# A change to a kernel

A Trainium2 kernel in raw Bass. Each change is traced through the code before it is run; then its result is given, and at the end why.

## The inputs

The reference program's inputs, by name, type and shape:

~~~text
L0_attn_x: float32 [2, 1024, 512]
L0_attn_W_in: float32 [512, 512]
L0_attn_W_out: float32 [512, 512]
L0_attn_log_A: float32 [32, 16]
L0_attn_W_dt: float32 [32, 512]
L0_attn_b_dt: float32 [32]
L0_ffn_w1: float32 [1365, 512]
L0_ffn_w3: float32 [1365, 512]
L0_ffn_w2: float32 [512, 1365]
L1_attn_q_kernel: float32 [16, 512, 128]
L1_attn_kv_kernel: float32 [2, 8, 512, 128]
L1_attn_out_kernel: float32 [16, 128, 512]
L1_attn_q_norm_scale: float32 [128]
L1_attn_k_norm_scale: float32 [128]
L1_ffn_router_weight: float32 [8, 512]
L1_ffn_gate_up_proj: float32 [8, 704, 512]
L1_ffn_down_proj: float32 [8, 512, 352]
L1_ffn_sh_gate_w: float32 [1408, 512]
L1_ffn_sh_up_w: float32 [1408, 512]
L1_ffn_sh_down_w: float32 [512, 1408]
L1_ffn_shared_gate_w: float32 [1, 512]
~~~

## The kernel

This version passes the check below. Parts that the changes do not touch are left out, as marked.

~~~python
from contextlib import ExitStack
import concourse.bass as bass
from concourse import mybir
F32 = mybir.dt.float32
F32R = mybir.dt.float32r
ALU = mybir.AluOpType
ACT = mybir.ActivationFunctionType
AX = mybir.AxisListType
P = 128
D = 512
KD = D // P
TOK = 2048
SEQ = 1024
BLK = 512
NB = TOK // BLK
TPB = BLK // P
# ... lines 17 to 29 left out
class BlockNorm:
    def __init__(self, nc, ctx, name, sem, y, x, xT_hi, xT_lo, turned, x_src, x_dst, y_done):
        self.nc, self.s, self.name = nc, sem, name
        self.y, self.x, self.xT_hi, self.xT_lo, self.turned = y, x, xT_hi, xT_lo, turned
        self.x_src, self.x_dst, self.y_done = x_src, x_dst, y_done
        self.slots = x.shape[1] // TPB if x is not None else 0
        sb = lambda n, w: ctx.enter_context(nc.sbuf_tensor(f"{name}_{n}", [P, TPB, w], F32))
        self.st, self.mv, self.ve, self.r, self.sh = sb("st", 6), sb("mv", 2), sb("ve", 1), sb("r", 1), sb("sh", 1)
        self.st2, self.mv2, self.ve2, self.r2 = sb("st2", 6), sb("mv2", 2), sb("ve2", 1), sb("r2", 1)
        self.nhalf = sb("nhalf", 1)
    def sem(self, n):
        return self.s(f"{self.name}_{n}")
    def yt(self, b, t):
        return self.y[:, TPB * b + t, :]
    def xb(self, b):
        return self.x[:, TPB * (b % self.slots):TPB * (b % self.slots) + TPB, :]
    def x_load(self, sp, b):
        if b >= self.slots:
            sp.wait_ge(self.sem(f"x_stored{b % self.slots}"), 16 * (b // self.slots))
            if self.xT_hi is not None:
                sp.wait_ge(self.sem("x_normed"), TPB * (b - self.slots + 1))
# ... lines 51 to 57 stand in the diff
        for k in range(self.slots):
# ... lines 59 to 66 stand in the diff
            dve.bn_aggr(mv[:, t, :], st[:, t, :]).then_inc(self.sem(tag + "_mv"), 1)
        dve.wait_ge(self.sem(tag + "_mv"), TPB * (b + 1))
        dve.tensor_scalar(ve[:], mv[:, :, 1:2], LN_EPS, None, ALU.add).then_inc(self.sem(tag + "_var"), 1)
    def _rstd(self, pool, b, ve, r, tag):
        if b == 0:
            pool.wait_ge(self.sem("nhalf"), 1)
        pool.wait_ge(self.sem(tag + "_var"), b + 1)
        pool.tensor_tensor(r[:], ve[:], self.nhalf[:], ALU.pow).then_inc(self.sem(tag + "_rstd"), 1)
    def y_stats(self, dve, b):
        self.y_done(dve, b)
        self._stats(dve, b, lambda t: self.yt(b, t), self.st, self.mv, self.ve, "y")
    def y_rstd(self, pool, b):
        self._rstd(pool, b, self.ve, self.r, "y")
    def y_shift(self, dve, b):
        dve.wait_ge(self.sem("y_rstd"), b + 1)
        dve.scalar_tensor_tensor(out=self.sh[:], in0=self.mv[:, :, 0:1], scalar=-1.0, in1=self.r[:],
                                 op0=ALU.mult, op1=ALU.mult).then_inc(self.sem("y_shift"), 1)
    def y_norm(self, act, b):
        act.wait_ge(self.sem("y_shift"), b + 1)
# ... lines 86 to 101 stand in the diff
        self._rstd(pool, b, self.ve2, self.r2, "x")
    def x_norm(self, dve, b):
        dve.wait_ge(self.sem("x_rstd"), b + 1)
        for t in range(TPB):
            dve.tensor_scalar(self.yt(b, t), self.xsrc(b, t), self.mv2[:, t, 0:1], self.r2[:, t, :],
                              ALU.subtract, ALU.mult).then_inc(self.sem("x_normed"), 1)
    def turn(self, pe, b, ident, tiles=range(TPB)):
        nbank = self.turned.shape[1]
        for t in tiles:
            n = TPB * b + t
            pe.wait_ge(self.sem("x_normed"), n + 1)
            if n >= nbank:
                pe.wait_ge(self.sem("xT_lo"), n - nbank + 1)
            for c in range(KD):
                mm = pe.transpose(self.turned[:, n % nbank, P * c:P * (c + 1)], self.yt(b, t)[:, P * c:P * (c + 1)],
                                  ident[:])
            mm.then_inc(self.sem("turned"), 1)
    def _turned(self, n):
        return self.turned[:, n % self.turned.shape[1], :].rearrange("p (c t) -> p c t", c=KD)
    def hi(self, act, b, tiles=range(TPB)):
        for t in tiles:
            n = TPB * b + t
            act.wait_ge(self.sem("turned"), n + 1)
            act.activation(self.xT_hi[:, :, P * n:P * (n + 1)], self._turned(n), ACT.Copy) \
                .then_inc(self.sem("xT_hi"), 1)
    def lo(self, dve, b, tiles=range(TPB)):
        for t in tiles:
            n = TPB * b + t
            dve.wait_ge(self.sem("xT_hi"), n + 1)
            dve.tensor_tensor(self.xT_lo[:, :, P * n:P * (n + 1)], self._turned(n),
                              self.xT_hi[:, :, P * n:P * (n + 1)].bitcast(F32), ALU.subtract) \
                .then_inc(self.sem("xT_lo"), 1)
def passes(pe, out, terms):
    for i, (lhsT, rhs) in enumerate(terms):
        mm = pe.matmul(out, lhsT, rhs, start=(i == 0), stop=(i == len(terms) - 1))
    return mm
HEADS = 32
FFN1_CHUNKS = 11
def recurrence_phase(nc, io, keep):
    xT_hi, xT_lo, y, ident = keep["xT_hi"], keep["xT_lo"], keep["y"], keep["ident"]
    with ExitStack() as ctx:
        s = Sems(nc, ctx, "rec")
# ... lines 144 to 153 stand in the diff
        sel_raw, sel = sb("sel_raw", [HEADS, D]), sb("sel", [HEADS, D], F32R)
        bdt = sb("bdt", [HEADS, 1])
# ... lines 156 to 174 stand in the diff
            def x_in(b):
# ... lines 176 to 185 stand in the diff
            x_in(1)
            sp.dma_start(raw[:, 1, :], io["W_out"]).then_inc(s("W_out"), 16)
            for b in range(2, NB):
                x_in(b)
            post.x_load(sp, 0)
# ... lines 191 to 203 stand in the diff
                    post.x_load(sp, b)
            post.x_store(sp, NB - 1)
            post.stores_done(sp)
        @block.gpsimd
        def _(pool):
# ... lines 209 to 222 stand in the diff
                dve.wait_ge(s(f"x_in{b}"), 16)
                pre.x_stats(dve, b)
# ... lines 225 to 312 stand in the diff
                act.activation(relu[:], ps_dt[0:HEADS, :], ACT.Relu, bias=bdt[:]).then_inc(s("sp_step"), 1)
                act.activation(lnexp[:], ps_dt[0:HEADS, :], ACT.Abs, bias=bdt[:]).then_inc(s("sp_step"), 1)
                act.wait_ge(s("sp_step"), 3 * b + 2)
                act.activation(lnexp[:], lnexp[:], ACT.Exp, scale=-1.0).then_inc(s("sp_step"), 1)
                act.wait_ge(s("sp_step"), 3 * b + 3)
                act.activation(lnexp[:], lnexp[:], ACT.Ln, bias=1.0).then_inc(s("softplus"), 1)
                act.wait_ge(s("dt"), b + 1)
# ... lines 320 to 408 stand in the diff
GRAN = 32
CPG = 3
class Swiglu:
    def __init__(self, nc, ctx, s, name, io_gu, io_d, n_chunks, ternary, keep, x_src, x_dst, last_phase):
        self.nc, self.s, self.ternary, self.keep = nc, s, ternary, keep
# ... lines 414 to 416 left out
        self.last_phase = last_phase
        sb = lambda n, shape, dt=F32: ctx.enter_context(nc.sbuf_tensor(f"{name}_{n}", shape, dt))
        ps = lambda n, shape: ctx.enter_context(nc.psum_tensor(f"{name}_{n}", shape, F32))
# ... lines 420 to 423 left out
            self.scale = sb("scale", [P, 16])
# ... lines 425 to 432 left out
        self.norm = BlockNorm(nc, ctx, name + "_n", s, keep["y"], x, None if last_phase else keep["xT_hi"], keep["xT_lo"], self.ps_t,
                              x_src, x_dst, lambda dve, b: dve.wait_ge(s("acc"), TPB * (4 * (self.groups - 1) + b + 1)))
    def size(self, g):
# ... lines 436 to 457 left out
    def load_coef(self, sp, g, b):
# ... lines 459 to 461 left out
        src = self.io_coef
# ... lines 463 to 467 left out
    def sp_program(self, sp):
        nm = self.norm
# ... lines 470 to 534 left out
    def gu_products(self, pe, g, b, c, first):
        s, q = self.s, self.qn(g, b, c)
        slot = q % 2 if isinstance(g, int) else (CPG * b + c) % 2
        hi, lo = self.keep["xT_hi"], self.keep["xT_lo"]
# ... lines 539 to 542 left out
        bb = slice(BLK * b, BLK * (b + 1))
# ... lines 544 to 551 left out
    def d_products(self, pe, g, b, size):
# ... lines 553 to 557 left out
        for t in range(TPB):
# ... lines 559 to 561 left out
            tt = slice(P * t, P * (t + 1))
# ... lines 563 to 568 left out
    def pe_program(self, pe):
        ident = self.keep["ident"]
        def body(g, first, last):
            size = self.size(g) if last else CPG
# ... lines 573 to 596 left out
    def silu(self, act, g, b, c):
# ... lines 598 to 602 left out
        scale = self.scale[:, 6:7] if self.ternary else 1.0
# ... lines 604 to 611 left out
    def act_program(self, act):
        nm = self.norm
        def body(g, first, last):
            size = self.size(g) if last else CPG
# ... lines 616 to 663 left out
    def add_up(self, dve, g, b, first):
        s, n = self.s, NB * g + b
        for t in range(TPB):
            dve.wait_ge(s("down"), TPB * n + t + 1)
            yt = self.keep["y"][:, TPB * b + t, :]
# ... lines 669 to 672 left out
    def dve_program(self, dve):
        nm, norms = self.norm, not self.last_phase
        def body(g, first, last):
            size = self.size(g) if last else CPG
            for b in range(NB):
                for c in range(size):
# ... lines 679 to 683 left out
                    if c == 0:
# ... lines 685 to 690 left out
                        if last and b >= 1:
                            nm.y_stats(dve, b - 1)
                        if last and norms and b >= 2:
                            nm.lo(dve, b - 2, (0, 1))
                    else:
                        if c == 1 and b == 0 and not first:
                            if self.ternary:
                                self.tern_d(dve, g, size, 9 * g + 2 * size)
                            else:
                                self.wd_lo_(dve, g, size)
                        self.split_lo(dve, g, b, c - 1)
                        if c == 1 and last and b >= 1:
# ... lines 703 to 712 stand in the diff
                            if c < nsz:
                                self.tern_gu(dve, g + 1, c, 9 * g + 9 + 2 * c)
                        else:
                            self.w_lo(dve, g + 1, c)
# ... lines 717 to 724 left out
        if norms:
            nm.x_norm(dve, b - 1)
        self.add_up(dve, g, b, False)
        if norms:
# ... lines 729 to 736 stand in the diff
        nm, s = self.norm, self.s
        nm.const(pool)
        pool.memset(self.keep["y"][:, TPB * (NB - 1):TPB * NB, :], 0.0).then_inc(s("y_zero"), 1)
        def body(g, first, last):
            size = self.size(g) if last else CPG
            for b in range(NB):
                for c in range(size):
                    if last and b >= 1 and c == 1:
                        nm.y_rstd(pool, b - 1)
                    if not self.ternary:
                        q = self.qn(g, b, c)
                        slot = q % 2 if isinstance(g, int) else (CPG * b + c) % 2
                        pool.wait_ge(s("ps_read"), q + 1)
                        if c == 0:
# ... lines 751 to 760 stand in the diff
def ternary_phase(nc, io, keep):
    with ExitStack() as ctx:
        s = Sems(nc, ctx, "ffn")
        f = Swiglu(nc, ctx, s, "ffn", io["ffn_gu"], io["ffn_d"], FFN1_CHUNKS, True, keep, io["x_mid"], io["x_mid"],
# ... lines 765 to 778 left out
        def _(dve):
            dve.reduce_sum(tot[:, 0:3], keep["abs_sum"][:], AX.X).then_inc(s("tot"), 1)
# ... lines 781 to 784 left out
            dve.tensor_scalar(f.scale[:, 0:3], mean[:, 0:3], 0.5, None, ALU.mult).then_inc(s("scale"), 1)
            dve.tensor_scalar(f.scale[:, 3:6], mean[:, 0:3], -0.5, None, ALU.mult).then_inc(s("scale"), 1)
            dve.tensor_copy(f.scale[:, 6:7], mean[:, 0:1]).then_inc(s("scale"), 1)
            dve.tensor_tensor(f.scale[:, 7:8], mean[:, 1:2], mean[:, 2:3], ALU.mult).then_inc(s("scale"), 1)
# ... lines 789 to 801 left out
def experts_phase(nc, io, keep):
    NL = 10
    with ExitStack() as ctx:
# ... lines 805 to 807 left out
        sb = lambda n, shape, dt=F32: ctx.enter_context(nc.sbuf_tensor("moe_" + n, shape, dt))
# ... lines 809 to 818 left out
        ident = keep["ident"]
# ... lines 820 to 897 left out
        def _(pe):
            pe.wait_ge(s("rw_lo"), 1)
            for b in range(NB):
                bb = slice(BLK * b, BLK * (b + 1))
# ... lines 902 to 905 left out
            for t in range(NT):
                mm = pe.transpose(f.ps_t[:, 0, NL * t:NL * (t + 1)], lgT[:, P * t:P * (t + 1)], ident[0:NL, 0:NL])
            mm.then_inc(s("lg_turned"), 1)
            def turn_coefficients(pe):
                pe.wait_ge(s("wts"), 1)
                for b in range(NB):
                    if b >= 2:
                        pe.wait_ge(s("coefT"), b - 1)
                    for t in range(TPB):
                        mm = pe.transpose(f.ps_t[0:EXPERTS + 1, b % 2, P * t:P * (t + 1)], wts[:, TPB * b + t, :],
# ... lines 916 to 921 left out
WT = 3
# ... lines 923 to 926 left out
def attention_phase(nc, io, keep):
    with ExitStack() as ctx:
        s = Sems(nc, ctx, "att")
        sb = lambda n, shape, dt=F32: ctx.enter_context(nc.sbuf_tensor("att_" + n, shape, dt))
        ps = lambda n, shape: ctx.enter_context(nc.psum_tensor("att_" + n, shape, F32))
        xT_hi, xT_lo, y, ident = keep["xT_hi"], keep["xT_lo"], keep["y"], keep["ident"]
# ... lines 933 to 953 left out
        norm = BlockNorm(nc, ctx, "n", s, y, x, xT_hi, xT_lo, ps_x, io["x_mid"], io["x_mid"],
                         lambda dve, b: dve.wait_ge(s("acc"), NT * (KVH - 1) + TPB * (b + 1)))
# ... lines 956 to 1007 left out
        def _(pool):
# ... lines 1009 to 1012 left out
            def step(k, i, lagged):
# ... lines 1014 to 1020 left out
                if sc:
# ... lines 1022 to 1025 left out
                    for g in range(GRP):
                        p = pr[:, j % 2, g, WT * P - w:WT * P]
                        pool.tensor_scalar(p, p, ri[:, j % 2, g:g + 1], 1.0, ALU.mult, ALU.mult).then_inc(s("p"), 1)
                if now:
                    pool.wait_ge(s("rot"), now[1] + 1)
                    pool.tensor_tensor(rot[:, i % 2, :], rot[:, i % 2, :], rot2[:], ALU.add).then_inc(s("roped"), 1)
# ... lines 1032 to 1040 stand in the diff
            dve.wait_ge(s("tables"), 16 * 11)
            for j in range(2):
                for c in range(2):
                    t = tab[:, j, c, :, :]
                    dve.scalar_tensor_tensor(out=t, in0=t, scalar=ATTN_SCALE if j == 0 else 1.0,
                                             in1=gain[:, j, c, :].unsqueeze(1).broadcast_to([P, BT, HD]),
                                             op0=ALU.mult, op1=ALU.mult).then_inc(s("tab"), 1)
            dve.wait_ge(s("tab"), 4)
            dve.wait_ge(s("y_zero"), 1)
            def step(k, i, lagged):
# ... lines 1051 to 1056 left out
                if now and i == OUT_LAG:
                    dve.wait_ge(s("o_hi"), k + 1)
                    dve.tensor_tensor(o_lo[:], raw_o[:], o_hi[:].bitcast(F32), ALU.subtract).then_inc(s("o_lo"), 1)
# ... lines 1060 to 1123 left out
                if vv:
                    j, m = vv
                    dve.wait_ge(s("v_hi"), m + 1)
                    dve.tensor_tensor(v_lo[:, j % BT, :], qkv[:, j % 2, 3 * HD:D], v_hi[:, j % BT, :].bitcast(F32),
                                      ALU.subtract).then_inc(s("v_lo"), 1)
                pv = lagged(PV_LAG)
                if pv:
                    j, m = pv
                    dve.wait_ge(s("e_hi"), m + 1)
                    dve.tensor_tensor(e_lo[:, j % 2, :, :], ps_e[:, 0:GRP * P].rearrange("p (g t) -> p g t", g=GRP),
                                      e_hi[:, j % 2, :, :].bitcast(F32), ALU.subtract).then_inc(s("e_lo"), 1)
                out = lagged(OUT_LAG)
                if out:
                    j, m = out
                    dve.wait_ge(s("out"), m + 1)
                    dve.tensor_tensor(y[:, j, :], ps_o[:], y[:, j, :], ALU.add).then_inc(s("acc"), 1)
                for b, at in NORM_AT.items():
# ... lines 1141 to 1154 stand in the diff
        @block.scalar
        def _(act):
            def step(k, i, lagged):
                now = lagged(0)
                if now and i == 0:
                    act.wait_ge(s("raw_w"), 16 * (k + 1))
                    wait(act, "proj", NT * k)
                    for c in range(KD):
                        act.activation(w_hi[:, c, :], raw_w[:, c, :], ACT.Copy).then_inc(s("w_hi"), 1)
                if now and i == OUT_LAG:
                    act.wait_ge(s("raw_o"), 16 * (k + 1))
                    wait(act, "out", NT * k)
                    act.activation(o_hi[:], raw_o[:], ACT.Copy).then_inc(s("o_hi"), 1)
# ... lines 1168 to 1224 left out
        def _(pe):
            def project(k, i, n):
# ... lines 1227 to 1229 left out
                tt = slice(P * i, P * (i + 1))
                passes(pe, ps_x[:, 0, :], [(l[:, c, tt], r_[:, c, :]) for c in range(KD) for l, r_ in
                                           ((xT_hi, w_hi), (xT_hi, w_lo), (xT_lo, w_hi))]).then_inc(s("proj"), 1)
            def step(k, i, lagged):
# ... lines 1234 to 1237 left out
                if tn:
# ... lines 1239 to 1241 left out
                    for h in range(3):
                        mm = pe.transpose(ps_t[:, P * h:P * (h + 1)], rot[:, j % 2, P * h:P * (h + 1)], ident[:])
                    mm.then_inc(s("turned"), 1)
                sc = lagged(SCORE_LAG)
                if sc:
# ... lines 1247 to 1251 left out
                    for g in range(GRP):
                        mm = passes(pe, ps_s[:, g, 0:w], [(q_hi[:, j % 2, g, :], k_hi[:, kk]),
# ... lines 1254 to 1257 left out
                if pt:
# ... lines 1259 to 1262 left out
                    for u in range(w):
                        for g in range(GRP):
                            mm = pe.transpose(ps_pt[:, u, g, :], pr[:, j % 2, g, P * (WT - w + u):P * (WT - w + u + 1)],
# ... lines 1266 to 1294 left out
def build(nc, io):
    with ExitStack() as ctx:
        sb = lambda n, shape, dt=F32: ctx.enter_context(nc.sbuf_tensor(n, shape, dt))
        keep = {
            "ident": sb("ident", [P, P]),
            "xT_hi": sb("xT_hi", [P, KD, TOK], F32R),
            "xT_lo": sb("xT_lo", [P, KD, TOK], F32R),
            "y": sb("y", [P, NT, D]),
            "abs_sum": sb("abs_sum", [P, 3, FFN1_CHUNKS]),
# ... lines 1304 to 1308 left out
def lay_out(np, f):
    def kxm(w):
        return np.ascontiguousarray(w.T.reshape(KD, P, -1).transpose(1, 0, 2))
# ... lines 1312 to 1329 left out
    qkv = qkv.reshape(KVH, KD, P, 4 * HD).transpose(0, 2, 1, 3)
    out_w = f["L1_attn_out_kernel"].reshape(KVH, GRP, HD, D).transpose(0, 2, 1, 3)
    sel = np.zeros((HEADS, D), np.float32)
    sel[np.arange(D) // (D // HEADS), np.arange(D)] = 1.0
    half = HD // 2
    timescale = (np.float32(10000.0) ** (np.arange(0, HD, 2, dtype=np.float32) / np.float32(HD))).astype(np.float32)
    angle = (np.arange(SEQ, dtype=np.float32)[:, None] / timescale).astype(np.float32)
    cos, sin = np.cos(angle).astype(np.float32), np.sin(angle).astype(np.float32)
    by_tile = lambda a: np.ascontiguousarray(a.reshape(BT, P, HD).transpose(1, 0, 2))
    t, c = np.arange(P)[:, None], np.arange(WT * P)[None, :] - (WT - 1) * P
    mask = np.where((c <= t) & (t - c < 256), 0.0, MASKED).astype(np.float32)
# ... lines 1341 to 1347 stand in the diff
        "qkv_w": c_(qkv), "out_w": c_(out_w), "q_gain": f["L1_attn_q_norm_scale"], "k_gain": f["L1_attn_k_norm_scale"],
        "cos": by_tile(np.concatenate([cos, cos], 1)), "sin": by_tile(np.concatenate([-sin, sin], 1)), "mask": mask,
        "moe_gu": gate_up(gate, up), "moe_d": c_(down).reshape(MOE_CHUNKS, P, D), "router": kxm(router),
        "lower": c_(np.broadcast_to(np.tril(np.ones((EXPERTS, EXPERTS), np.float32), -1), (P, EXPERTS, EXPERTS))),
    }
def kernel(**inputs):
# ... lines 1354 to 1359 left out
    io = {k: nc.dram_tensor("in_" + k, a.shape, F32, kind="ExternalInput").ap() for k, a in arrays.items()}
    io["x_mid"] = nc.dram_tensor("x_mid", (TOK, D), F32, kind="Internal").ap()
    io["coef"] = nc.dram_tensor("coef", (4 * MOE_CHUNKS, TOK), F32, kind="Internal").ap()
    io["out"] = nc.dram_tensor("out_0", (TOK, D), F32, kind="ExternalOutput").ap()
# ... lines 1364 to 1366 left out
~~~

## The check

Each version is built for the chip and then run in the instruction-level simulator with its race detector on. The run must end, and the outputs must be finite and agree with the reference within bounds. A version can fail by a data race, a semaphore race, a deadlock, NaN or inf, wrong values, a read of memory that it has not written, or a refusal by the build. The simulator fills memory that was never written with NaN and refuses most reads of bytes that still belong to an earlier tile.

## Change 1, to the kernel above

~~~diff
--- before.py
+++ after.py
@@ -51,7 +51,7 @@
         sp.dma_start(self.xb(b), self.x_src[BLK * b:BLK * (b + 1), :].rearrange("(t p) d -> p t d", p=P)) \
             .then_inc(self.sem(f"x_loaded{b % self.slots}"), 16)
     def x_store(self, sp, b):
-        sp.wait_ge(self.sem("x_new"), b + 1)
+        sp.wait_ge(self.sem("x_new"), TPB * (b + 1))
         sp.dma_start(self.x_dst[BLK * b:BLK * (b + 1), :].rearrange("(t p) d -> p t d", p=P), self.xb(b)) \
             .then_inc(self.sem(f"x_stored{b % self.slots}"), 16)
     def stores_done(self, sp):
@@ -59,8 +59,10 @@
             sp.wait_ge(self.sem(f"x_stored{k}"), 16 * len(range(k, NB, self.slots)))
     def const(self, pool):
         pool.memset(self.nhalf[:], -0.5).then_inc(self.sem("nhalf"), 1)
-    def _stats(self, dve, b, src, st, mv, ve, tag):
+    def _stats(self, dve, b, src, st, mv, ve, tag, ready=None):
         for t in range(TPB):
+            if ready:
+                dve.wait_ge(self.sem(ready), TPB * b + t + 1)
             dve.bn_stats(st[:, t, :], src(t)).then_inc(self.sem(tag + "_part"), 1)
         dve.wait_ge(self.sem(tag + "_part"), TPB * (b + 1))
         for t in range(TPB):
@@ -86,16 +88,15 @@
         for t in range(TPB):
             act.activation(self.yt(b, t), self.yt(b, t), ACT.Identity, bias=self.sh[:, t, :],
                            scale=self.r[:, t, :]).then_inc(self.sem("y_normed"), 1)
-    def x_add(self, dve, b, stats=True):
-        dve.wait_ge(self.sem(f"x_loaded{b % self.slots}"), 16 * (b // self.slots + 1))
-        dve.wait_ge(self.sem("y_normed"), TPB * (b + 1))
-        dve.tensor_tensor(self.xb(b), self.xb(b), self.y[:, TPB * b:TPB * (b + 1), :], ALU.add) \
-            .then_inc(self.sem("x_new"), 1)
-        if stats:
-            dve.wait_ge(self.sem("x_new"), b + 1)
-            self.x_stats(dve, b)
+    def x_add(self, pool, b):
+        pool.wait_ge(self.sem(f"x_loaded{b % self.slots}"), 16 * (b // self.slots + 1))
+        for t in range(TPB):
+            pool.wait_ge(self.sem("y_normed"), TPB * b + t + 1)
+            pool.tensor_tensor(self.xb(b)[:, t, :], self.xb(b)[:, t, :], self.yt(b, t), ALU.add) \
+                .then_inc(self.sem("x_new"), 1)
     def x_stats(self, dve, b):
-        self._stats(dve, b, lambda t: self.xsrc(b, t), self.st2, self.mv2, self.ve2, "x")
+        self._stats(dve, b, lambda t: self.xsrc(b, t), self.st2, self.mv2, self.ve2, "x",
+                    None if self.x is None else "x_new")
     def xsrc(self, b, t):
         return self.xb(b)[:, t, :] if self.x is not None else self.yt(b, t)
     def x_rstd(self, pool, b):
@@ -144,10 +145,10 @@
         sb = lambda n, shape, dt=F32: ctx.enter_context(nc.sbuf_tensor("rec_" + n, shape, dt))
         ps = lambda n, shape: ctx.enter_context(nc.psum_tensor("rec_" + n, shape, F32))
         raw = sb("raw", [P, 2, KD * D])
+        a = sb("a", [P, KD, BLK])
         win_hi, win_lo = sb("win_hi", [P, KD, D], F32R), sb("win_lo", [P, KD, D], F32R)
         wout_hi, wout_lo = sb("wout_hi", [P, KD, D], F32R), sb("wout_lo", [P, KD, D], F32R)
         wdt_hi, wdt_lo = sb("wdt_hi", [P, KD, P], F32R), sb("wdt_lo", [P, KD, P], F32R)
-        xp_hi, xp_lo = sb("xp_hi", [P, KD, BLK], F32R), sb("xp_lo", [P, KD, BLK], F32R)
         ys_hi, ys_lo = sb("ys_hi", [P, KD, BLK], F32R), sb("ys_lo", [P, KD, BLK], F32R)
         lnexp, relu = sb("lnexp", [HEADS, BLK]), sb("relu", [HEADS, BLK])
         dt_hi, dt_lo = sb("dt_hi", [HEADS, BLK], F32R), sb("dt_lo", [HEADS, BLK], F32R)
@@ -156,19 +157,15 @@
         decay = sb("decay", [P, KD])
         carry = sb("carry", [P, KD])
         x = sb("x", [P, TPB, D])
-        absw = sb("absw", [P, 3, BLK])
-        raw_dt = absw[:, 0, :].rearrange("p (c h) -> p c h", c=KD)
-        ps_xp, ps_dt, ps_dtb = ps("ps_xp", [P, 2, BLK]), ps("ps_dt", [P, BLK]), ps("ps_dtb", [P, 2, BLK])
-        ps_out, ps_t1, ps_t2 = ps("ps_out", [P, D]), ps("ps_t1", [P, 1, D]), ps("ps_t2", [P, 1, D])
-        xp = raw[:, 0, :].rearrange("p (c t) -> p c t", c=KD)
-        a = raw[:, 1, :].rearrange("p (c t) -> p c t", c=KD)
+        absw = sb("absw", [P, 2, 3, BLK])
+        raw_dt = absw[:, 0, 0, :].rearrange("p (c h) -> p c h", c=KD)
+        ps_xp, ps_dt, ps_dtb = ps("ps_xp", [P, 2, BLK]), ps("ps_dt", [P, BLK]), ps("ps_dtb", [P, BLK])
+        ps_out, ps_t1, ps_t2 = ps("ps_out", [P, 2, D]), ps("ps_t1", [P, 1, D]), ps("ps_t2", [P, 1, D])
+        def xp(b, c):
+            return raw[:, b % 2, BLK * c:BLK * (c + 1)]
         pre = BlockNorm(nc, ctx, "pre", s, y, None, xT_hi, xT_lo, ps_t1, None, None, None)
         post = BlockNorm(nc, ctx, "post", s, y, x, xT_hi, xT_lo, ps_t2, io["x"], io["x_mid"],
                          lambda dve, b: dve.wait_ge(s("y_out"), TPB * (b + 1)))
-        def y_out(act, b):
-            for t in range(TPB):
-                act.wait_ge(s("ps_out"), TPB * b + t + 1)
-                act.activation(y[:, TPB * b + t, :], ps_out[:], ACT.Copy).then_inc(s("y_out"), 1)
         block = ctx.enter_context(nc.Block())
         @block.sync
         def _(sp):
@@ -176,10 +173,11 @@
                 sp.dma_start(y[:, TPB * b:TPB * (b + 1), :],
                              io["x"][BLK * b:BLK * (b + 1), :].rearrange("(t p) d -> p t d", p=P)) \
                     .then_inc(s(f"x_in{b}"), 16)
+            x_in(0)
             sp.dma_start(ident[:], io["ident"]).then_inc(s("ident"), 16)
-            x_in(0)
             sp.dma_start(raw[:, 0, :], io["W_in"]).then_inc(s("W_in"), 16)
             sp.dma_start(raw_dt, io["W_dt"]).then_inc(s("W_dt"), 16)
+            sp.dma_start(a[:], io["W_in_rows"]).then_inc(s("W_in_rows"), 16)
             sp.dma_start(sel_raw[:], io["sel"]).then_inc(s("small"), 16)
             sp.dma_start(bdt[:], io["b_dt"]).then_inc(s("small"), 16)
             sp.dma_start(decay[:], io["log_A"]).then_inc(s("small"), 16)
@@ -191,13 +189,13 @@
             n = 0
             for b in range(NB):
                 for _k in range(3 if b < NB - 1 else FFN1_CHUNKS - 9):
-                    if n:
-                        sp.wait_ge(s("abs_sum"), 3 * n)
-                    else:
+                    if n >= 2:
+                        sp.wait_ge(s("abs_sum"), 3 * n - 3)
+                    elif n == 0:
                         sp.wait_ge(s("wdt_lo"), 1)
-                    sp.dma_start(absw[:, 0:2, :], io["ffn_gu"][n].rearrange("p (s m) -> p s m", s=2)) \
-                        .then_inc(s("absw"), 16)
-                    sp.dma_start(absw[:, 2, :], io["ffn_d"][n]).then_inc(s("absw"), 16)
+                    sp.dma_start(absw[:, n % 2, 0:2, :], io["ffn_gu"][n].rearrange("p (s m) -> p s m", s=2)) \
+                        .then_inc(s(f"absw{n % 2}"), 16)
+                    sp.dma_start(absw[:, n % 2, 2, :], io["ffn_d"][n]).then_inc(s(f"absw{n % 2}"), 16)
                     n += 1
                 if b >= 1:
                     post.x_store(sp, b - 1)
@@ -209,14 +207,15 @@
             pre.const(pool)
             post.const(pool)
             pre.x_rstd(pool, 0)
-            for b in range(NB):
-                if b + 1 < NB:
-                    pre.x_rstd(pool, b + 1)
+            pre.x_rstd(pool, 1)
+            for b in range(NB + 1):
                 if b >= 1:
                     post.y_rstd(pool, b - 1)
+                if b + 2 < NB:
+                    pre.x_rstd(pool, b + 2)
+                if b >= 1:
+                    post.x_add(pool, b - 1)
                     post.x_rstd(pool, b - 1)
-            post.y_rstd(pool, NB - 1)
-            post.x_rstd(pool, NB - 1)
         @block.vector
         def _(dve):
             def pre_stats(b):
@@ -225,88 +224,105 @@
             def weight_lo(name, src, hi, lo):
                 dve.wait_ge(s(name + "_hi"), 1)
                 dve.tensor_tensor(lo, src, hi.bitcast(F32), ALU.subtract).then_inc(s(name + "_lo"), 1)
+            def softplus(b):
+                dve.wait_ge(s("softplus"), b + 1)
+                dve.tensor_tensor(relu[:], relu[:], lnexp[:], ALU.add).then_inc(s("dt"), 1)
+                dve.wait_ge(s("dt_hi"), b + 1)
+                dve.tensor_tensor(dt_lo[:], relu[:], dt_hi[:].bitcast(F32), ALU.subtract).then_inc(s("dt_lo"), 1)
+            def scan(b, c):
+                dve.wait_ge(s("xp"), KD * b + c + 1)
+                dve.wait_ge(s("a"), KD * b + c + 1)
+                if b % (SEQ // BLK) and c == 0:
+                    dve.wait_ge(s("carry"), b)
+                dve.tensor_tensor_scan(xp(b, c), a[:, c, :], xp(b, c),
+                                       carry[:, c:c + 1] if b % (SEQ // BLK) else 0.0, ALU.mult, ALU.add) \
+                    .then_inc(s("ys"), 1)
+            def keep_state(b):
+                dve.wait_ge(s("ys"), KD * (b + 1))
+                dve.tensor_copy(carry[:], raw[:, b % 2, :].rearrange("p (c t) -> p c t", c=KD)[:, :, BLK - 1]) \
+                    .then_inc(s("carry"), 1)
+            def split_ys(b, chunks):
+                for c in chunks:
+                    dve.wait_ge(s("ys_hi"), KD * b + c + 1)
+                    dve.tensor_tensor(ys_lo[:, c, :], xp(b, c), ys_hi[:, c, :].bitcast(F32), ALU.subtract) \
+                        .then_inc(s("ys_lo"), 1)
             pre_stats(0)
             pre.x_norm(dve, 0)
             weight_lo("win", raw[:, 0, :], win_hi[:].rearrange("p c e -> p (c e)"), win_lo[:].rearrange("p c e -> p (c e)"))
             weight_lo("wdt", raw_dt, wdt_hi[:], wdt_lo[:])
+            weight_lo("rows", a[:], ys_hi[:], ys_lo[:])
+            pre.lo(dve, 0)
             dve.wait_ge(s("small"), 48)
             dve.tensor_copy(sel[:], sel_raw[:]).then_inc(s("sel"), 1)
             dve.wait_ge(s("expA"), 1)
             dve.tensor_scalar(decay[:], decay[:], -1.0, None, ALU.mult).then_inc(s("decay"), 1)
-            pre.lo(dve, 0)
+            pre_stats(1)
+            pre.x_norm(dve, 1)
+            dve.wait_ge(s("wz_hi"), 1)
+            dve.tensor_tensor(wdt_lo[:, :, 0:HEADS], ps_dt[:, 0:P].rearrange("p (c h) -> p c h", c=KD),
+                              wdt_hi[:, :, 0:HEADS].bitcast(F32), ALU.subtract).then_inc(s("wz_lo"), 1)
+            weight_lo("wout", raw[:, 1, :], wout_hi[:].rearrange("p c e -> p (c e)"), wout_lo[:].rearrange("p c e -> p (c e)"))
+            softplus(0)
+            pre.lo(dve, 1)
+            for c in range(KD):
+                scan(0, c)
+            keep_state(0)
+            softplus(1)
             for b in range(NB):
-                if b + 1 < NB:
-                    pre_stats(b + 1)
-                for c in range(KD):
-                    dve.wait_ge(s("xp"), KD * b + c + 1)
-                    dve.tensor_tensor(xp_lo[:, c, :], xp[:, c, :], xp_hi[:, c, :].bitcast(F32), ALU.subtract) \
-                        .then_inc(s("xp_lo"), 1)
-                if b == 0:
-                    weight_lo("wout", raw[:, 1, :], wout_hi[:].rearrange("p c e -> p (c e)"), wout_lo[:].rearrange("p c e -> p (c e)"))
-                if b + 1 < NB:
-                    pre.x_norm(dve, b + 1)
-                    pre.lo(dve, b + 1)
-                dve.wait_ge(s("softplus"), b + 1)
-                dve.tensor_tensor(relu[:], relu[:], lnexp[:], ALU.add).then_inc(s("dt"), 1)
-                dve.wait_ge(s("dt_hi"), b + 1)
-                dve.tensor_tensor(dt_lo[:], relu[:], dt_hi[:].bitcast(F32), ALU.subtract).then_inc(s("dt_lo"), 1)
-                for c in range(KD):
-                    dve.wait_ge(s("a"), KD * b + c + 1)
-                    if b % (SEQ // BLK) and c == 0:
-                        dve.wait_ge(s("carry"), b)
-                    dve.tensor_tensor_scan(xp[:, c, :], a[:, c, :], xp[:, c, :],
-                                           carry[:, c:c + 1] if b % (SEQ // BLK) else 0.0, ALU.mult, ALU.add) \
-                        .then_inc(s("ys"), 1)
-                dve.wait_ge(s("ys"), KD * (b + 1))
-                dve.tensor_copy(carry[:], xp[:, :, BLK - 1]).then_inc(s("carry"), 1)
-                for c in range(KD):
-                    dve.wait_ge(s("ys_hi"), KD * b + c + 1)
-                    dve.tensor_tensor(ys_lo[:, c, :], xp[:, c, :], ys_hi[:, c, :].bitcast(F32), ALU.subtract) \
-                        .then_inc(s("ys_lo"), 1)
-                if b >= 2:
-                    post.lo(dve, b - 2)
                 if b >= 1:
                     post.y_stats(dve, b - 1)
+                split_ys(b, (0, 1))
+                if b >= 1:
                     post.y_shift(dve, b - 1)
-                    post.x_add(dve, b - 1)
+                split_ys(b, (2, 3))
+                if b + 2 < NB:
+                    pre_stats(b + 2)
+                    pre.x_norm(dve, b + 2)
+                if b + 1 < NB:
+                    scan(b + 1, 0)
+                    scan(b + 1, 1)
+                if b >= 1:
+                    post.x_stats(dve, b - 1)
+                if b + 1 < NB:
+                    scan(b + 1, 2)
+                    scan(b + 1, 3)
+                    keep_state(b + 1)
+                if b >= 1:
                     post.x_norm(dve, b - 1)
-            post.lo(dve, NB - 2)
+                if b + 2 < NB:
+                    pre.lo(dve, b + 2)
+                    softplus(b + 2)
+                if b >= 1:
+                    post.lo(dve, b - 1)
             post.y_stats(dve, NB - 1)
             post.y_shift(dve, NB - 1)
-            post.x_add(dve, NB - 1)
+            post.x_stats(dve, NB - 1)
             post.x_norm(dve, NB - 1)
             post.lo(dve, NB - 1)
         @block.scalar
         def _(act):
-            def abs_sums(n):
-                act.wait_ge(s("absw"), 32 * (n + 1))
+            chunk = [0]
+            def abs_sums():
+                n = chunk[0]
+                if n == FFN1_CHUNKS:
+                    return
+                chunk[0] += 1
+                act.wait_ge(s(f"absw{n % 2}"), 32 * (n // 2 + 1))
                 for w in range(3):
-                    act.activation(absw[:, w, :], absw[:, w, :], ACT.Abs,
+                    act.activation(absw[:, n % 2, w, :], absw[:, n % 2, w, :], ACT.Abs,
                                    accum_out=keep["abs_sum"][:, w, n:n + 1]).then_inc(s("abs_sum"), 1)
-            act.wait_ge(s("W_in"), 16)
-            act.activation(win_hi[:].rearrange("p c e -> p (c e)"), raw[:, 0, :], ACT.Copy).then_inc(s("win_hi"), 1)
-            act.wait_ge(s("W_dt"), 16)
-            act.activation(wdt_hi[:], raw_dt, ACT.Copy).then_inc(s("wdt_hi"), 1)
-            act.wait_ge(s("small"), 48)
-            act.activation(decay[:], decay[:], ACT.Exp).then_inc(s("expA"), 1)
-            pre.hi(act, 0)
-            act.wait_ge(s("W_out"), 16)
-            act.activation(wout_hi[:].rearrange("p c e -> p (c e)"), raw[:, 1, :], ACT.Copy).then_inc(s("wout_hi"), 1)
-            n = 0
-            for b in range(NB):
-                for c in range(KD):
-                    q = KD * b + c
-                    act.wait_ge(s("ps_xp"), q + 1)
-                    if b == 0 and c == 0:
-                        act.wait_ge(s("win_lo"), 1)
-                    if b >= 1:
-                        act.wait_ge(s("ps_dt"), b)
-                        act.wait_ge(s("ys_lo"), KD * (b - 1) + c + 1)
-                        act.wait_ge(s("carry"), b)
-                    act.activation(xp_hi[:, c, :], ps_xp[:, q % 2, :], ACT.Copy).then_inc(s("xp_hi"), 1)
-                    act.activation(xp[:, c, :], ps_xp[:, q % 2, :], ACT.Copy).then_inc(s("xp"), 1)
-                if b + 1 < NB:
-                    pre.hi(act, b + 1)
+            def xp_out(b, c):
+                q = KD * b + c
+                act.wait_ge(s("ps_xp"), q + 1)
+                if b == 0 and c == 0:
+                    act.wait_ge(s("win_lo"), 1)
+                if b == 1 and c == 0:
+                    act.wait_ge(s("wout_lo"), 1)
+                if b >= 2:
+                    act.wait_ge(s("ys_lo"), KD * (b - 2) + c + 1)
+                    act.wait_ge(s("carry"), b - 1)
+                act.activation(xp(b, c), ps_xp[:, q % 2, :], ACT.Copy).then_inc(s("xp"), 1)
+            def softplus(b):
                 act.wait_ge(s("ps_dt"), b + 1)
                 if b >= 1:
                     act.wait_ge(s("dt_lo"), b)
@@ -320,89 +336,159 @@
                 if b >= 1:
                     act.wait_ge(s("ps_dtb"), KD * b)
                 act.activation(dt_hi[:], relu[:], ACT.Copy).then_inc(s("dt_hi"), 1)
-                if b >= 1:
-                    y_out(act, b - 1)
-                for c in range(KD):
-                    q = KD * b + c
-                    act.wait_ge(s("ps_dtb"), q + 1)
-                    if q == 0:
-                        act.wait_ge(s("decay"), 1)
-                        act.wait_ge(s("wout_lo"), 1)
-                    if b >= 1 and c == 0:
-                        act.wait_ge(s("ys"), KD * b)
-                    act.activation(a[:, c, :], ps_dtb[:, q % 2, :], ACT.Exp, scale=decay[:, c:c + 1]) \
-                        .then_inc(s("a"), 1)
+            def decays(b, c):
+                q = KD * b + c
+                act.wait_ge(s("ps_dtb"), q + 1)
+                if q == 0:
+                    act.wait_ge(s("decay"), 1)
+                    act.wait_ge(s("rows_lo"), 1)
+                if b >= 1 and c == 0:
+                    act.wait_ge(s("ys"), KD * b)
+                act.activation(a[:, c, :], ps_dtb[:], ACT.Exp, scale=decay[:, c:c + 1]).then_inc(s("a"), 1)
+            def y_out(b, tiles):
+                for t in tiles:
+                    n = TPB * b + t
+                    act.wait_ge(s("ps_out"), n + 1)
+                    act.activation(y[:, n, :], ps_out[:, n % 2, :], ACT.Copy).then_inc(s("y_out"), 1)
+            act.wait_ge(s("W_in"), 16)
+            act.activation(win_hi[:].rearrange("p c e -> p (c e)"), raw[:, 0, :], ACT.Copy).then_inc(s("win_hi"), 1)
+            act.wait_ge(s("W_dt"), 16)
+            act.activation(wdt_hi[:], raw_dt, ACT.Copy).then_inc(s("wdt_hi"), 1)
+            pre.hi(act, 0, (0, 1))
+            act.wait_ge(s("W_in_rows"), 16)
+            act.activation(ys_hi[:], a[:], ACT.Copy).then_inc(s("rows_hi"), 1)
+            pre.hi(act, 0, (2, 3))
+            act.wait_ge(s("small"), 48)
+            act.activation(decay[:], decay[:], ACT.Exp).then_inc(s("expA"), 1)
+            act.wait_ge(s("ps_wz"), 1)
+            act.activation(lnexp[:], ps_dtb[0:HEADS, :], ACT.Copy).then_inc(s("wz"), 1)
+            xp_out(0, 0)
+            xp_out(0, 1)
+            act.wait_ge(s("wz_turned"), 1)
+            act.activation(wdt_hi[:, :, 0:HEADS], ps_dt[:, 0:P].rearrange("p (c h) -> p c h", c=KD), ACT.Copy) \
+                .then_inc(s("wz_hi"), 1)
+            act.wait_ge(s("W_out"), 16)
+            act.activation(wout_hi[:].rearrange("p c e -> p (c e)"), raw[:, 1, :], ACT.Copy).then_inc(s("wout_hi"), 1)
+            xp_out(0, 2)
+            xp_out(0, 3)
+            softplus(0)
+            pre.hi(act, 1)
+            for c in range(KD):
+                decays(0, c)
+            softplus(1)
+            for b in range(NB):
                 for c in range(KD):
                     act.wait_ge(s("ys"), KD * b + c + 1)
-                    if b >= 1:
+                    if b >= 1 and c == 0:
                         act.wait_ge(s("ps_out"), TPB * b)
-                    act.activation(ys_hi[:, c, :], xp[:, c, :], ACT.Copy).then_inc(s("ys_hi"), 1)
-                for _k in range(3 if b < NB - 1 else FFN1_CHUNKS - 9):
-                    abs_sums(n)
-                    n += 1
-                if b >= 2:
-                    post.hi(act, b - 2)
+                    act.activation(ys_hi[:, c, :], xp(b, c), ACT.Copy).then_inc(s("ys_hi"), 1)
+                if b + 1 < NB:
+                    xp_out(b + 1, 0)
                 if b >= 1:
                     post.y_norm(act, b - 1)
-            post.hi(act, NB - 2)
-            y_out(act, NB - 1)
+                if b + 1 < NB:
+                    xp_out(b + 1, 1)
+                    for c in range(KD):
+                        decays(b + 1, c)
+                        if c + 2 < KD:
+                            xp_out(b + 1, c + 2)
+                    abs_sums()
+                if b + 2 < NB:
+                    pre.hi(act, b + 2)
+                y_out(b, (0,))
+                abs_sums()
+                y_out(b, (1,))
+                abs_sums()
+                y_out(b, (2,))
+                if b + 2 < NB:
+                    softplus(b + 2)
+                y_out(b, (3,))
+                if b >= 1:
+                    post.hi(act, b - 1)
             post.y_norm(act, NB - 1)
             post.hi(act, NB - 1)
         @block.tensor
         def _(pe):
-            def out_proj(b):
-                for t in range(TPB):
+            def xp_product(b, c):
+                q = KD * b + c
+                if c == 0:
+                    pe.wait_ge(pre.sem("xT_lo"), TPB * (b + 1))
+                if q == 0:
+                    pe.wait_ge(s("win_lo"), 1)
+                if q >= 2:
+                    pe.wait_ge(s("xp"), q - 1)
+                bb, cc = slice(BLK * b, BLK * (b + 1)), slice(P * c, P * (c + 1))
+                passes(pe, ps_xp[:, q % 2, :], [(l[:, k, cc], r[:, k, bb]) for k in range(KD)
+                                                for l, r in ((win_hi, xT_hi), (win_hi, xT_lo), (win_lo, xT_hi))]) \
+                    .then_inc(s("ps_xp"), 1)
+            def dt_product(b):
+                bb = slice(BLK * b, BLK * (b + 1))
+                pe.wait_ge(pre.sem("xT_lo"), TPB * (b + 1))
+                if b == 0:
+                    pe.wait_ge(s("wz_lo"), 1)
+                else:
+                    pe.wait_ge(s("softplus"), b)
+                passes(pe, ps_dt[:], [(l[:, k, :], r[:, k, bb]) for k in range(KD)
+                                      for l, r in ((wdt_hi, xT_hi), (wdt_hi, xT_lo), (wdt_lo, xT_hi))]) \
+                    .then_inc(s("ps_dt"), 1)
+            def dt_spread(b, c):
+                q = KD * b + c
+                pe.wait_ge(s("dt_lo"), b + 1)
+                if q == 0:
+                    pe.wait_ge(s("sel"), 1)
+                else:
+                    pe.wait_ge(s("a"), q)
+                cc = slice(P * c, P * (c + 1))
+                passes(pe, ps_dtb[:], [(sel[:, cc], dt_hi[:]), (sel[:, cc], dt_lo[:])]).then_inc(s("ps_dtb"), 1)
+            def out_product(b, tiles):
+                for t in tiles:
                     n = TPB * b + t
                     if t == 0:
                         pe.wait_ge(s("ys_lo"), KD * (b + 1))
                         pe.wait_ge(s("wout_lo"), 1)
-                    if n:
-                        pe.wait_ge(s("y_out"), n)
+                    if n >= 2:
+                        pe.wait_ge(s("y_out"), n - 1)
                     tt = slice(P * t, P * (t + 1))
-                    passes(pe, ps_out[:], [(l[:, c, tt], r[:, c, :]) for c in range(KD)
-                                           for l, r in ((ys_hi, wout_hi), (ys_hi, wout_lo), (ys_lo, wout_hi))]) \
+                    passes(pe, ps_out[:, n % 2, :], [(l[:, c, tt], r[:, c, :]) for c in range(KD) for l, r in
+                                                     ((ys_hi, wout_hi), (ys_hi, wout_lo), (ys_lo, wout_hi))]) \
                         .then_inc(s("ps_out"), 1)
             pe.wait_ge(s("ident"), 16)
             pre.turn(pe, 0, ident)
+            pe.wait_ge(s("wdt_lo"), 1)
+            pe.wait_ge(s("rows_lo"), 1)
+            passes(pe, ps_dtb[:], [(l[:, k, :], r[:, k, :]) for k in range(KD)
+                                   for l, r in ((wdt_hi, ys_hi), (wdt_hi, ys_lo), (wdt_lo, ys_hi))]) \
+                .then_inc(s("ps_wz"), 1)
+            xp_product(0, 0)
+            pe.wait_ge(s("wz"), 1)
+            for c in range(KD):
+                mm = pe.transpose(ps_dt[:, HEADS * c:HEADS * (c + 1)], lnexp[:, P * c:P * (c + 1)],
+                                  ident[0:HEADS, 0:HEADS])
+            mm.then_inc(s("wz_turned"), 1)
+            xp_product(0, 1)
+            dt_product(0)
+            xp_product(0, 2)
+            xp_product(0, 3)
+            pre.turn(pe, 1, ident)
+            for c in range(KD):
+                dt_spread(0, c)
+            dt_product(1)
             for b in range(NB):
-                bb = slice(BLK * b, BLK * (b + 1))
-                pe.wait_ge(pre.sem("xT_lo"), TPB * (b + 1))
-                if b == 0:
-                    pe.wait_ge(s("win_lo"), 1)
-                for c in range(KD):
-                    q = KD * b + c
-                    if q >= 2:
-                        pe.wait_ge(s("xp"), q - 1)
-                    cc = slice(P * c, P * (c + 1))
-                    passes(pe, ps_xp[:, q % 2, :], [(l[:, k, cc], r[:, k, bb]) for k in range(KD)
-                                                    for l, r in ((win_hi, xT_hi), (win_hi, xT_lo), (win_lo, xT_hi))]) \
-                        .then_inc(s("ps_xp"), 1)
                 if b + 1 < NB:
-                    pre.turn(pe, b + 1, ident)
-                pe.wait_ge(s("xp_lo"), KD * (b + 1))
-                if b == 0:
-                    pe.wait_ge(s("wdt_lo"), 1)
-                else:
-                    pe.wait_ge(s("softplus"), b)
-                passes(pe, ps_dt[:], [(l[:, k, :], r[:, k, :]) for k in range(KD)
-                                               for l, r in ((wdt_hi, xp_hi), (wdt_hi, xp_lo), (wdt_lo, xp_hi))]) \
-                    .then_inc(s("ps_dt"), 1)
+                    xp_product(b + 1, 0)
+                    xp_product(b + 1, 1)
+                    for c in range(KD):
+                        dt_spread(b + 1, c)
+                        if c + 2 < KD:
+                            xp_product(b + 1, c + 2)
+                if b + 2 < NB:
+                    pre.turn(pe, b + 2, ident)
+                out_product(b, (0, 1, 2))
+                if b + 2 < NB:
+                    dt_product(b + 2)
+                out_product(b, (3,))
                 if b >= 1:
-                    out_proj(b - 1)
-                pe.wait_ge(s("dt_lo"), b + 1)
-                if b == 0:
-                    pe.wait_ge(s("sel"), 1)
-                for c in range(KD):
-                    q = KD * b + c
-                    if q >= 2:
-                        pe.wait_ge(s("a"), q - 1)
-                    cc = slice(P * c, P * (c + 1))
-                    passes(pe, ps_dtb[:, q % 2, :], [(sel[:, cc], dt_hi[:]), (sel[:, cc], dt_lo[:])]) \
-                        .then_inc(s("ps_dtb"), 1)
-                if b >= 2:
-                    post.turn(pe, b - 2, ident)
-            post.turn(pe, NB - 2, ident)
-            out_proj(NB - 1)
+                    post.turn(pe, b - 1, ident)
             post.turn(pe, NB - 1, ident)
 MOE_CHUNKS = 33
 EXPERTS, I_MOE, I_SHARED = 8, 352, 1408
@@ -703,10 +789,8 @@
                             nm.y_shift(dve, b - 1)
                             if norms and b >= 2:
                                 nm.lo(dve, b - 2, (2, 3))
-                            if size == 2:
-                                nm.x_add(dve, b - 1, norms)
-                        if c == 2 and last and b >= 1:
-                            nm.x_add(dve, b - 1, norms)
+                        if c == size - 1 and last and norms and b >= 1:
+                            nm.x_stats(dve, b - 1)
                     if b == NB - 1 and not last:
                         if self.ternary:
                             nsz = self.last_size if isinstance(g, int) and g + 1 == self.groups - 1 else CPG
@@ -729,8 +813,8 @@
             nm.lo(dve, b - 1)
         nm.y_stats(dve, b)
         nm.y_shift(dve, b)
-        nm.x_add(dve, b, norms)
         if norms:
+            nm.x_stats(dve, b)
             nm.x_norm(dve, b)
             nm.lo(dve, b)
     def pool_program(self, pool):
@@ -751,10 +835,13 @@
                             pool.wait_ge(s(f"coef{b % 2}"), 16 * CPG * (2 * g + b // 2 + 1))
                         pool.tensor_tensor(self.h[:, slot, :], self.h[:, slot, :], self.coef[:, b % 2, c, :],
                                            ALU.mult).then_inc(s("h"), 1)
-                if last and b >= 1 and not self.last_phase:
-                    nm.x_rstd(pool, b - 1)
+                if last and b >= 1:
+                    nm.x_add(pool, b - 1)
+                    if not self.last_phase:
+                        nm.x_rstd(pool, b - 1)
         self.peel(pool, body)
         nm.y_rstd(pool, NB - 1)
+        nm.x_add(pool, NB - 1)
         if not self.last_phase:
             nm.x_rstd(pool, NB - 1)
 FFN1_HIDDEN = 1365
@@ -1032,9 +1119,11 @@
                 for b, at in NORM_AT.items():
                     if isinstance(k, int) and (k, i) == at:
                         norm.y_rstd(pool, b)
+                        norm.x_add(pool, b)
                         norm.x_rstd(pool, b)
             heads(pool, step)
             norm.y_rstd(pool, NB - 1)
+            norm.x_add(pool, NB - 1)
             norm.x_rstd(pool, NB - 1)
         @block.vector
         def _(dve):
@@ -1141,14 +1230,14 @@
                     if isinstance(k, int) and (k, i) == at:
                         norm.y_stats(dve, b)
                         norm.y_shift(dve, b)
-                        norm.x_add(dve, b)
+                        norm.x_stats(dve, b)
                         norm.x_norm(dve, b)
             heads(dve, step)
             norm.lo(dve, 0)
             norm.y_stats(dve, NB - 1)
             norm.y_shift(dve, NB - 1)
             norm.lo(dve, 1)
-            norm.x_add(dve, NB - 1)
+            norm.x_stats(dve, NB - 1)
             norm.lo(dve, 2)
             norm.x_norm(dve, NB - 1)
             norm.lo(dve, NB - 1)
@@ -1341,7 +1430,9 @@
     c_ = np.ascontiguousarray
     return {
         "x": f["L0_attn_x"].reshape(TOK, D),
-        "W_in": kxm(f["L0_attn_W_in"]).reshape(P, KD * D), "W_out": kxm(f["L0_attn_W_out"]).reshape(P, KD * D),
+        "W_in": kxm(f["L0_attn_W_in"]).reshape(P, KD * D),
+        "W_in_rows": c_(f["L0_attn_W_in"].reshape(KD, P, D).transpose(1, 0, 2)),
+        "W_out": kxm(f["L0_attn_W_out"]).reshape(P, KD * D),
         "W_dt": kxm(pad_rows(f["L0_attn_W_dt"], P)), "b_dt": f["L0_attn_b_dt"].reshape(HEADS, 1),
         "log_A": c_(f["L0_attn_log_A"].reshape(KD, P).T), "sel": sel, "ident": np.eye(P, dtype=np.float32),
         "ffn_gu": gate_up(w1, w3), "ffn_d": w2.reshape(FFN1_CHUNKS, P, D),
~~~

### Trace

1. Hunks in order.
- `x_store`: the `x_new` wait becomes TPB·(b+1).
- `_stats`: optional per-tile wait on `ready`.
- `x_add`: moves to GpSimd, one `x_new` increment per tile; `x_stats` waits on `x_new`.
- Allocation: new `a`; `xp_hi`, `xp_lo` go; `absw` doubles; `ps_dtb` one bank, `ps_out` two; `xp(b, c)` uses `raw[:, b % 2]`.
- SP: `x_in(0)` first; `W_in_rows` loads into `a`; `absw` slots with semaphores `absw0`, `absw1`.
- Pool, DVE, ACT, PE programs of the recurrence: reordered; a weight fold passes through `ys_hi`, `ys_lo`, `ps_dtb`, `lnexp`, `ps_dt` into `wdt_hi`, `wdt_lo`.
- Swiglu and attention: `x_add` on Pool, `x_stats` on DVE.
- `lay_out`: adds `W_in_rows`.

2. Space. PSUM banks: 2+1+1+2+1+1 = 8, which fits. SBUF per partition: `a` +8 KiB, `absw` +6 KiB, `xp_hi` and `xp_lo` −16 KiB, net −2 KiB.

3. Operands. `x_add` on Pool touches `x` and `y`, both SBUF, so it is legal. The transposes take `lnexp` [32, 128] with `ident[0:32, 0:32]` and write [128, 32] in fp32. `ps_dt[:, 0:P]` viewed as [P, 4, 32] matches `wdt_hi[:, :, 0:HEADS]`. Shapes agree.

4. The fold's value. `kxm(W_in)` holds W_in[e, d] with d on partitions, so xp[e] = Σ_d W_in[e, d]·x[d]. `W_in_rows[p, k, d]` = W_in[128k+p, d]. The product of `wdt[:, k, :]` with it gives Wz[h, d] = Σ_e W_dt[h, e]·W_in[e, d]. Transposed chunk c puts d = 128c+p on partitions, the layout `wdt[:, c, h]` needs against `xT`. Columns 32 and up keep the padding and feed only `ps_dt` rows that are never read. The algebra holds, with hi and lo parts kept.

5. The fold's ordering.
- `rows_hi` reads `a` after `W_in_rows` ≥ 16; `decays(0,0)` overwrites `a` after `rows_lo`.
- ACT rewrites `wdt_hi` after `wz_turned`, which follows `wz`, `ps_wz`, `wdt_lo`.
- DVE reads `ps_dt` after `wz_hi`; `dt_product(0)` overwrites it after `wz_lo`.
- `dt_spread(0,0)` overwrites `ps_dtb` on PE, which waited on `wz` earlier.
- `softplus(0)` overwrites `lnexp` after `ps_dt` ≥ 1, later than the transposes; the Trainium skill, PSUM — Partial Sum Buffer, states that matmuls complete in program order.
- The first `ys_hi` write follows ACT's wait on `ps_wz`; the first `ys_lo` write follows `ys_hi`.
Each link has its wait.

6. `raw` slots. `xp_out(0,0)` waits on `win_lo`, `xp_out(1,0)` on `wout_lo`. `xp_out(2,c)` waits `ys_lo` ≥ c+1 and `carry` ≥ 1; `xp_out(3,3)` waits `ys_lo` ≥ 8 and `carry` ≥ 2. `keep_state(1)` overwrites `carry` after `ys` ≥ 8; `scan(3,0)` waits `carry` ≥ 3. All previous readers of the slot are covered.

7. `ps_dtb` and `a`. `dt_spread` q waits `a` ≥ q: q=5 waits for decay 4 to have read the bank. `decays(b,0)` waits `ys` ≥ 4b before overwriting `a`. `softplus(b)` writes `dt_hi` after `ps_dtb` ≥ 4b. DVE writes `dt_lo` after `dt_hi` ≥ b+1, which inherits that wait. One bank suffices.

8. Does `y_out` overwrite `y` before `pre.turn` reads it? `y_out(b)` waits on `ps_out`, and `pre.turn(b)` precedes `out_product(b)` on PE. `ps_out` slot n%2 is rewritten after `y_out` ≥ n−1. `ys_hi` of block b waits `ps_out` ≥ 4b, all of block b−1's products. No overlap remains.

9. Does `post.lo(b-1)` overwrite `xT` columns still being read? Readers of block b−1 on PE are `xp_product(b-1)` and `dt_product(b-1)`, both earlier on PE than `post.turn(b-1)`, which gates `post.hi` and then `post.lo`.

10. `x` with one slot. SP order as printed: load 0; trip 1 `x_store(0)`, `x_load(1)`; the condition line around `x_load` is only partly printed. `x_load(1)` waits `x_stored0` ≥ 16 and `x_normed` ≥ 4. `x_store(0)` waits `x_new` ≥ 4. `x_stats` tile t waits `x_new` ≥ 4b+t+1. `x_norm` overwrites `y` tiles that Pool read, after DVE has waited on `x_new` ≥ 4(b+1). `mv`, `r`, `sh` reuse: `y_stats(b)` comes after DVE's `x_stats(b-1)`, which follows `y_normed` ≥ 4b through `x_add`. In the last phase `x_stats` is skipped, so DVE loses its wait on `y_normed`. That needs its own step.

11. Last phase (`norms` False). Before, `x_add(dve, b-1)` waited `y_normed` ≥ 4b on DVE. Now DVE runs `y_stats(b)` and `y_shift(b)` with no such wait. `y_shift(b)` writes `sh`, and Pool's `y_rstd(b)` writes `r`; `y_norm(b-1)` on ACT reads both. Pool: `x_add(pool, b-1)` waits `y_normed` ≥ 4b before `y_rstd(b)` is issued, so `r` is covered. `y_shift(b)` waits `y_rstd` ≥ b+1, which follows that Pool wait, so `sh` is covered. Could `_stats(b)` overwrite `mv` under `y_shift(b-1)`? Formerly the `y_normed` wait proved that `y_shift` had finished. Now `bn_aggr` follows a wait on `y_part`, an increment of later DVE instructions, with other DVE work between. The DVE queue is strict FIFO and this is a write after a read on one engine. Any further wait sits in lines left out; this stays a residual risk.

12. Deadlock in the recurrence. Prologue: DVE `pre.lo(0)` needs `xT_hi` 1..4; ACT `pre.hi(0,(2,3))` needs `turned` 3, which needs `xT_lo` 2. DVE first passes `rows_hi`, issued by ACT after `hi` tile 1, which needs `turned` 2, hence `xT_lo` ≥ 1 since `ps_t1` has nbank = 1: `turn` n=1 waits `xT_lo` ≥ n−nbank+1 = 1. Is `xT_lo` 1 produced before `rows_hi`?
- DVE order: `weight_lo("win")`, `weight_lo("wdt")`, `weight_lo("rows", ...)`, then `pre.lo(dve, 0)`. `weight_lo("rows")` opens with `dve.wait_ge(s("rows_hi"), 1)`.
- ACT order: `pre.hi(act, 0, (0, 1))`, then the copy that increments `rows_hi`. Tile 1 waits `turned` ≥ 2.
- PE: `pre.turn(pe, 0, ident)`; n=0 gives `turned` = 1; n=1 ≥ nbank waits `xT_lo` ≥ 1.
- `ps_t1` is `[P, 1, D]`, so nbank = 1 is confirmed.
PE waits on `xT_lo` 1, made only by `pre.lo(dve, 0)`; DVE stands before it waiting on `rows_hi`; ACT stands before `rows_hi` waiting on `turned` 2; PE makes that only after `xT_lo` 1. The cycle is closed on every schedule.

13. What runs before the stall? `x_in(0)`, the statistics and `x_norm` of block 0, the `win` and `wdt` splits, `turn` tile 0 and `hi` tile 0, each behind its own wait. SP: `absw` slot 0 loads after `wdt_lo` ≥ 1, which covers both readers of `raw_dt`; slot 1 (n=1) writes fresh bytes; two DMAs share `absw0`, but the only wait is for the full 32 and is never reached. n=2 waits `abs_sum` ≥ 3 and blocks. Pool blocks at `pre.x_rstd(pool, 1)`. Nothing faulty executes ahead of the cycle.

14. Remaining places. Attention keeps the chain `y_norm`, `x_add`, `x_stats`, `x_rstd`, with Pool in that order; the ACT lines are left out. `abs_sums` totals 3+3+3+2 = 11 chunks, matching SP. None of this is reached.

15. Forecast. The cycle in step 12 among PE (`xT_lo` ≥ 1), DVE (`rows_hi` ≥ 1) and ACT (`turned` ≥ 2) is certain and lies in the prologue of the first phase. The `mv` reuse of step 11 is only possible and far later. The build should accept the kernel, and the run is expected to stop in a deadlock.

Verdict before the run: it deadlocks (chance of passing: 2 in 100).

### Result

The version deadlocked.

~~~text
DeadlockException: Deadlock detected!
simulate(): machine quiescent with 33 timeline(s) still parked — deadlock:
  core 0 I-123: parked on SemWait { wait: SyncWait { sync_type: semaphore, id: 120, ant_name: Some("rec_pre_x_var"), wait_mode: sem_ge_imm, wait_value: Some(2), wait_reg: None }, receive_overhead_ns: 35 }
  core 0 I-206: parked on SemWait { wait: SyncWait { sync_type: semaphore, id: 133, ant_name: Some("rec_rows_hi"), wait_mode: sem_ge_imm, wait_value: Some(1), wait_reg: None }, receive_overhead_ns: 7 }
[cut]
~~~

## Trying a fix

Step 12 found this cycle: `rec_rows_hi` ≥ 1 at I-206 is DVE's wait in `weight_lo("rows", ...)`. `rec_pre_x_var` ≥ 2 at I-123 is Pool's `pre.x_rstd(pool, 1)`, a follower. The message is cut. DVE must supply `lo` tiles 0 and 1 before that wait.

~~~diff
--- before.py
+++ after.py
@@ -251,6 +251,7 @@
             weight_lo("win", raw[:, 0, :], win_hi[:].rearrange("p c e -> p (c e)"), win_lo[:].rearrange("p c e -> p (c e)"))
             weight_lo("wdt", raw_dt, wdt_hi[:], wdt_lo[:])
+            pre.lo(dve, 0, (0, 1))
             weight_lo("rows", a[:], ys_hi[:], ys_lo[:])
-            pre.lo(dve, 0)
+            pre.lo(dve, 0, (2, 3))
             dve.wait_ge(s("small"), 48)
             dve.tensor_copy(sel[:], sel_raw[:]).then_inc(s("sel"), 1)
~~~

`xT_lo` 1 now needs only `hi` tile 0, so `turned` reaches 2, ACT passes tile 1 and issues `rows_hi`; the split then matches ACT's order, and tiles 2 and 3 follow. Counts and space stay unchanged. The recurrence order traces through without another cycle. The remaining risks are the `mv` reuse of step 11 and left-out waits around Pool's `x_add` in the later phases; both look smaller than the chance of a clean run. Chance of passing: 80 in 100.

The patched version passed the check.

The run confirms the split of `lo` as a cure: the check passes, with no second fault, and the `mv` reuse is accepted; the patched version was not run on a chip. The patch keeps the change and gives up only the early place of the `rows` split. "DVE must supply `lo` tiles 0 and 1" is too strong: `turned` 2 needs `xT_lo` ≥ 1, so tile 0 suffices. The forecast's later-phase risk rested partly on left-out lines.

## Why change 1 failed

The rule: a wait may not stand ahead of the work on which its own increment depends. With `nbank` 1, `turn` holds tile n ≥ 1 until `xT_lo` ≥ n, so the first `lo` has to precede any DVE wait that depends on `turned` ≥ 2. In the original kernel no DVE wait ahead of `pre.lo(dve, 0)` depended on `turned`. The waits are unsatisfiable on any schedule, so a chip would hang too (not run).

The trace in hindsight. Two asides are false. Step 10 calls the condition around `x_load` only partly printed, but the hunk ends with `if b >= 1:` and `post.x_store(sp, b - 1)`, and `post.x_load(sp, b)` is the next printed line at the same indent, so the SP order given there is fully shown. Step 11 says that any further wait sits in lines left out, but `y_stats` is printed and opens with `self.y_done(dve, b)`, which in Swiglu waits on `acc`, ahead of block b's `bn_aggr`. Step 12 holds and decided the case, and step 13's Pool stall at `pre.x_rstd(pool, 1)` agrees with the message. Steps 11 and 14 rested partly on left-out lines (the last-phase DVE waits, attention's ACT program).

To carry over. When a new cross-engine wait is inserted among the steps of a pipeline that recycles a buffer (here the one bank of `turn`, `hi` and `lo`), follow each engine's program to its first unmet wait and check that the increment it needs is not issued behind a wait that depends on it.
